# A change to a kernel

A Trainium2 kernel in raw Bass. Each change is traced through the code before it is run; then its result is given, and at the end why.

## The inputs

From the reference program:

~~~python
kernel_name = 'mk_hybrid_d1_jaxref_r8_c68f3c'
~~~

The reference program's inputs, by name, type and shape:

~~~text
L0_attn_a_x: float32 [4, 512, 128]
L0_attn_a_norm_w: float32 [2, 128]
L0_attn_a_in_proj_w: float32 [2, 512, 128]
L0_attn_a_conv_w: float32 [2, 256, 4]
L0_attn_a_conv_b: float32 [2, 256]
L0_attn_a_x_proj_w: float32 [2, 40, 256]
L0_attn_a_dt_w: float32 [2, 256, 8]
L0_attn_a_dt_b: float32 [2, 256]
L0_attn_a_A_log: float32 [2, 256, 16]
L0_attn_a_Dp: float32 [2, 256]
L0_attn_a_out_w: float32 [2, 128, 256]
L0_attn_b_Wq: float32 [128, 64]
L0_attn_b_Wk: float32 [128, 64]
L0_attn_b_Wg1: float32 [128, 16]
L0_attn_b_Wg2: float32 [16, 64]
L0_attn_b_Wv: float32 [128, 128]
L0_attn_b_Wg: float32 [128, 128]
L0_attn_b_bg: float32 [128]
L0_attn_b_Wo: float32 [128, 128]
L0_ffn_gate_w: float32 [8, 128]
L0_ffn_w1: float32 [8, 128, 512]
L0_ffn_b1: float32 [8, 512]
L0_ffn_w2: float32 [8, 512, 128]
L0_ffn_b2: float32 [8, 128]
~~~

## The kernel

This version passes the check below. Parts that the changes do not touch are left out, as marked.

~~~python
from contextlib import ExitStack
import numpy as np
import concourse.bass as bass
from concourse import mybir
P = 128
D = 128
B, SEQ = 4, 512
TOK = B * SEQ
NCH = 4
CH = TOK // NCH
LAYERS = 2
HALVES = 2
NST = 16
DTR = 8
# ... lines 15 to 17 left out
SPAN = 64
UNITS = TOK // SPAN
UPB = SEQ // SPAN
GRP = 4
# ... lines 22 to 47 left out
XW = 3 * 2 * NST + DTR
# ... lines 49 to 52 left out
def build(nc, io):
    with ExitStack() as ctx:
# ... lines 55 to 57 left out
        def sem(name):
            if name not in sems:
                sems[name] = ctx.enter_context(nc.semaphore(name))
            return sems[name]
        X = sb("X", [P, TOK])
        F = sb("F", [P, 8 * TOK])
        BIG = sb("BIG", [P, 12 * TOK])
        STK = sb("STK", [P, TOK], BF16)
        SEL = sb("SEL", [P, NST, P], BF16)
        AUX = sb("AUX", [P, TOK])
        WIN = sb("WIN", [P, LAYERS, 4 * P])
        XPW = sb("XPW", [P, LAYERS, HALVES, XW])
# ... lines 70 to 72 left out
        CST = sb("CST", [P, NCONST, P])
# ... lines 74 to 77 left out
        PS = ctx.enter_context(nc.psum_tensor("PS", [P, 8, CH], F32))
        ident = CST[:, C_ID, :]
# ... lines 80 to 86 left out
        def small(name, k=0):
            return SMT[:, SM[name] + k:SM[name] + k + 1]
        def ch(ap, c):
            return ap[:, c * CH:(c + 1) * CH]
        def flat(ap):
            return ap.rearrange("p a b -> p (a b)")
        xs = F[:, 0:2 * TOK].rearrange("p (m t) -> p m t", m=HALVES)
        zs = F[:, 2 * TOK:4 * TOK].rearrange("p (m t) -> p m t", m=HALVES)
        delta = F[:, 4 * TOK:6 * TOK].rearrange("p (m t) -> p m t", m=HALVES)
        u = F[:, 6 * TOK:8 * TOK].rearrange("p (m t) -> p m t", m=HALVES)
        Y = u
        def slot(par, k):
            return BIG[:, (9 * par + k) * 1024:(9 * par + k + 1) * 1024].rearrange("p (m t) -> p m t", m=HALVES)
# ... lines 100 to 105 stand in the diff
        state = BIG[:, 16384:18432].rearrange("p (m n t) -> p m n t", m=HALVES, n=NST)
        prod = [BIG[:, 18432 + k * 2048:20480 + k * 2048].rearrange("p (m n t) -> p m n t", m=HALVES, n=NST) for k in (0, 1)]
        rbm = [BIG[0:SPAN + NST, 22528 + k * 1024:23552 + k * 1024] for k in (0, 1)]
        ut = [AUX[0:SPAN + NST, k * 256:(k + 1) * 256] for k in (0, 1)]
        us = [AUX[:, 512 + k * 128:640 + k * 128].rearrange("p (m t) -> p m t", m=HALVES) for k in (0, 1)]
# ... lines 111 to 116 stand in the diff
        xdisp = F[:, 6144:6144 + SLOTS]
        hid = [F[:, 8704 + k * FJ * CAP:8704 + (k + 1) * FJ * CAP].rearrange("p (j s) -> p j s", j=FJ) for k in (0, 1)]
        xtok = F[:, 11264:11264 + TOK].rearrange("p (k d) -> p k d", d=P)
        fetched = F[:, 13312:13312 + TOK].rearrange("p (k d) -> p k d", d=P)
        diag = tile(3).rearrange("p (k d) -> p k d", d=P)
        B2R = STK[:, :].bitcast(F32).rearrange("p (e d) -> p e d", e=EXP)
# ... lines 123 to 159 left out
        def norm_act(act, k):
# ... lines 161 to 170 left out
            for c in range(NCH):
                act.wait_ge(sem("var_ps"), NCH * k + c + 1)
                nc.scalar.activation(ch(rs, c), PS[:, 4 + c, :], ACT.Ln, bias=eps_col).then_inc(sem("log_var"), 1)
            for c in range(NCH):
                act.wait_ge(sem("log_var"), NCH * k + c + 1)
                nc.scalar.activation(ch(rs, c), ch(rs, c), ACT.Exp, scale=-0.5).then_inc(sem("rstd"), 1)
        def norm_dve(dve, k):
            src, dst, xc, _, rs = norm_buffers(k)
            centre, w = NORMS[k]
            if centre:
                for c in range(NCH):
                    dve.wait_ge(sem("mean_ps"), NCH * centred_before(k) + c + 1)
                    nc.vector.tensor_tensor(ch(xc, c), ch(src, c), PS[:, c, :], ALU.subtract).then_inc(sem("centred"), 1)
            for c in range(NCH):
                dve.wait_ge(sem("rstd"), NCH * k + c + 1)
                if centre:
                    dve.wait_ge(sem("centred"), NCH * centred_before(k) + c + 1)
                    nc.vector.tensor_tensor(ch(dst, c), ch(xc, c), ch(rs, c), ALU.mult).then_inc(sem("norm_out"), 1)
                else:
                    nc.vector.scalar_tensor_tensor(out=ch(dst, c), in0=ch(src, c), scalar=small("norm_w", w),
                                                   in1=ch(rs, c), op0=ALU.mult, op1=ALU.mult).then_inc(sem("norm_out"), 1)
# ... lines 192 to 197 left out
        def _(sp):
            sp.dma_start(CST[:, :, :], io["consts"]).then_inc(sem("consts_loaded"), 16)
            sp.dma_start(X[:, :], io["x"]).then_inc(sem("x_loaded"), 16)
            sp.dma_start(SMT[:, :], io["small"]).then_inc(sem("small_loaded"), 16)
            sp.dma_start(WIN[:, :, :], io["w_in"]).then_inc(sem("mamba_loaded"), 16)
            sp.dma_start(XPW[:, :, :, :], io["w_x"]).then_inc(sem("mamba_loaded"), 16)
            sp.dma_start(DTW[96:96 + DTR + 1, :, :], io["w_dt"]).then_inc(sem("mamba_loaded"), 16)
            sp.dma_start(WOUT[:, :, :, :], io["w_out"]).then_inc(sem("mamba_loaded"), 16)
            sp.dma_start(F[0:96, 0:NST * P], io["sel"]).then_inc(sem("sel_loaded"), 16)
            sp.wait_ge(sem("zeros"), 1)
            for k in (0, 1):
                sp.dma_start(slots_in[k].rearrange("(p r) d -> p (r d)", p=P),
                             F[:, 6144:6144 + SLOTS]).then_inc(sem("slots_zeroed"), 16)
            for L in range(LAYERS):
# ... lines 212 to 218 stand in the diff
            sp.dma_start(W2[:, :, :, :], io["w2"]).then_inc(sem("experts_loaded"), 16)
            sp.dma_start(flat(B2R), io["b2"]).then_inc(sem("b2_loaded"), 16)
            for k in (0, 1):
                sp.wait_ge(sem("scattered"), 16 * NBLK * (k + 1))
                for e in range(EXP):
                    sp.dma_start(rows_in[:, NT * e:NT * e + 2, :],
                                 slots_in[k][e * CAP:e * CAP + 256, :].rearrange("(j p) d -> p j d", p=P)
                                 ).then_inc(sem(f"rows_loaded{e}"), 16)
                    sp.dma_start(rows_in[0:64, NT * e + 2, :],
                                 slots_in[k][e * CAP + 256:(e + 1) * CAP, :]).then_inc(sem(f"rows_loaded{e}"), 16)
                for e in range(EXP):
                    sp.wait_ge(sem("rows_made"), NT * (EXP * k + e + 1))
                    sp.dma_start(slots_out[k][e * CAP:e * CAP + 256, :].rearrange("(j p) d -> p j d", p=P),
# ... lines 232 to 234 left out
                if k == 0:
                    sp.dma_start(GW, io["w_gla"]).then_inc(sem("gla_loaded"), 16)
                    sp.dma_start(GC, io["gla_consts"]).then_inc(sem("gla_loaded"), 16)
            for c in range(NCH):
                sp.wait_ge(sem("moe_added"), NCH + c + 1)
                sp.dma_start(io["out"][:, c * CH:(c + 1) * CH], ch(X[:, :], c)).then_inc(sem("out_stored"), 16)
            sp.wait_ge(sem("slots_zeroed"), 32)
            sp.wait_ge(sem("rows_stored"), 16 * 2 * EXP * 2)
            sp.wait_ge(sem("out_stored"), 16 * NCH)
        @block.gpsimd
        def _(pool):
# ... lines 246 to 248 left out
            nc.gpsimd.tensor_copy(flat(SEL[0:96, :, :]), F[0:96, 0:NST * P]).then_inc(sem("sel_ready"), 1)
            for L in range(LAYERS):
                if L == 0:
                    pool.wait_ge(sem("norm_out"), norm_done(0))
                else:
                    pool.wait_ge(sem("state1"), L * UNITS)
                for par in (0, 1):
                    nc.gpsimd.memset(xpad(par)[:, :, 0:KCONV - 1], 0.0).then_inc(sem("pads_set"), 1)
                    pool.wait_ge(sem("pads_set"), 4 * L + 2 * par + 1)
                    nc.gpsimd.memset(rank(par)[96:P, :], 1.0).then_inc(sem("pads_set"), 1)
# ... lines 259 to 264 stand in the diff
                        pool.wait_ge(sem("ut_ps"), U0 + base + s - 1)
                    at = (base + s) * SPAN
                    sl = slice(at, at + SPAN) if isinstance(at, int) else bass.ds(at, SPAN)
                    nc.gpsimd.tensor_tensor(us[s % 2], delta[:, :, sl], xs[:, :, sl], ALU.mult).then_inc(sem("us_ready"), 1)
                def rows_of_b(s, base):
                    if not (isinstance(base, int) and base + s < 2):
                        pool.wait_ge(sem("v1_ps"), U0 + base + s - 1)
                        pool.wait_ge(sem("ut_ps"), U0 + base + s)
                    row = bt[:, base + s, :] if isinstance(base, int) else bt[:, bass.ds(base + s, 1), :].rearrange("p a n -> p (a n)")
                    nc.gpsimd.tensor_tensor(rbm[s % 2][0:SPAN, :].rearrange("p (n t) -> p n t", n=NST),
                                            CST[0:SPAN, C_MASK, 0:SPAN].unsqueeze(1).to_broadcast([SPAN, NST, SPAN]),
                                            row.unsqueeze(2).to_broadcast([SPAN, NST, SPAN]),
                                            ALU.mult).then_inc(sem("rb_ready"), 1)
# ... lines 278 to 300 stand in the diff
                    for s in range(2, UPB + 2):
                        pool_slot(s, UPB * b)
                for s in range(2, UPB):
                    pool_slot(s, UNITS - UPB, s + 2 < UPB)
                fold(UPB - 1, UNITS - UPB)
            for k in (0, 1):
                pool.wait_ge(sem("slots_zeroed"), 32)
                for t in range(NBLK):
# ... lines 309 to 311 left out
                    nc.gpsimd.indirect_dma_start(
                        out=slots_in[k], out_offset=bass.IndirectOffsetOnAxis(ap=IDX[:, 0, t:t + 1], axis=0),
# ... lines 314 to 322 left out
        def _(act):
            chain = [0]
            def link(ins):
                chain[0] += 1
                ins.then_inc(sem("act_chain"), 1)
                act.wait_ge(sem("act_chain"), chain[0])
# ... lines 329 to 331 left out
            nc.scalar.activation(flat(NEGA[:, :, :]), SMT[:, al:al + LAYERS * HALVES * NST], ACT.Exp).then_inc(sem("a_exp"), 1)
            norm_act(act, 0)
            for L in range(LAYERS):
                norm_act(act, 1 + L)
                act.wait_ge(sem("pads_set"), 4 * (L + 1))
                if L == 0:
# ... lines 338 to 351 stand in the diff
                            act.wait_ge(sem("inproj_ps"), 4 * q + m + 1)
# ... lines 353 to 379 stand in the diff
                        m, n = divmod(8 * part + j, NST)
                        sl = slice(tok0, tok0 + GRP * SPAN) if isinstance(tok0, int) else bass.ds(tok0, GRP * SPAN)
                        ins = nc.scalar.activation(
                            dec[gpar][:, m, :, n, 1:SPAN],
                            delta[:, m, sl].rearrange("p (j t) -> p j t", j=GRP)[:, :, 1:SPAN],
                            ACT.Exp, scale=NEGA[:, HALVES * L + m, n:n + 1])
                    if part == GRP - 1:
                        ins.then_inc(sem("decays_ready"), 1)
                def act_slot(s, base, group=True, turned=True):
                    if turned:
                        act.wait_ge(sem("ut_ps"), U0 + base + s + 3)
                        act.wait_ge(sem("v1_ps"), U0 + base + s + 1)
                        nc.scalar.activation(ut[s % 2], PS[0:SPAN + NST, 6, 0:256], ACT.Copy).then_inc(sem("ut_out"), 1)
                    if group:
                        g = s // GRP + 1
# ... lines 395 to 410 stand in the diff
                act_slot(0, 0)
                act_slot(1, 0)
                with act.Fori(0, B - 1) as b:
                    for s in range(2, UPB + 2):
# ... lines 415 to 422 stand in the diff
                nc.scalar.activation(RT[:, 1, :], RT[:, 0, :], ACT.Exp).then_inc(sem("route_exp"), 1)
                for c in range(NCH):
                    act.wait_ge(sem("rows_ps"), NCH * k + c + 1)
                    nc.scalar.activation(flat(xtok[:, 4 * c:4 * c + 4, :]), PS[:, 4 + c, :], ACT.Copy
                                         ).then_inc(sem("token_rows"), 1)
                for e in range(EXP):
                    for j in range(FJ):
# ... lines 430 to 432 left out
                        nc.scalar.activation(hid[e % 2][:, j, :], PS[:, 2 + j, 0:CAP], ACT.Relu,
                                             bias=small("b1", FJ * e + j)).then_inc(sem("hidden"), 1)
# ... lines 435 to 438 left out
            nc.scalar.activation(tile(5)[0:16, :], flat(PS[0:16, 0:4, :]), ACT.Copy).then_inc(sem("rank16"), 1)
# ... lines 440 to 444 left out
            nc.scalar.activation(tile(1)[0:kr, :], tile(0)[0:kr, :], ACT.Ln, bias=1.0).then_inc(sem("kg_log"), 1)
            act.wait_ge(sem("log_gate"), 1)
            nc.scalar.activation(tile(0)[0:kr, :], tile(2)[0:kr, :], ACT.Exp, scale=1.0 / 16).then_inc(sem("gla_decay"), 1)
            for c in range(NCH):
                act.wait_ge(sem("gate_ps"), c + 1)
                nc.scalar.activation(ch(xs[:, 0, :], c), PS[:, c, :], ACT.Silu, bias=small("bg")).then_inc(sem("gate_out"), 1)
            for i in range(2 * GT):
# ... lines 452 to 454 left out
                if i % GT == GT - 1:
                    th = i // GT
                    act.wait_ge(sem("o_ps"), th + 1)
                    nc.scalar.activation(tile(6)[:, th * QTOK:(th + 1) * QTOK], flat(PS[:, 6:8, :]), ACT.Copy
# ... lines 459 to 462 left out
        def _(dve):
            chain = [0]
            def link(ins):
                chain[0] += 1
                ins.then_inc(sem("dve_chain"), 1)
                dve.wait_ge(sem("dve_chain"), chain[0])
# ... lines 469 to 493 stand in the diff
                        if c >= 2:
                            dve.wait_ge(sem("xs_ready"), q - 1)
                        for j in range(KCONV):
                            for m in range(HALVES):
                                if j == 0:
                                    dve.wait_ge(sem("xb_out"), HALVES * q + m + 1)
                                tap = xpad(c % 2)[:, m, j:j + SEQ]
                                acc = slot(c % 2, 0)[:, m, :]
                                w = small("conv_w", KCONV * (HALVES * L + m) + j)
                                if j == 0:
                                    ins = nc.vector.tensor_scalar(acc, tap, w, small("conv_b", HALVES * L + m), ALU.mult, ALU.add)
                                else:
                                    ins = nc.vector.scalar_tensor_tensor(out=acc, in0=tap, scalar=w, in1=acc, op0=ALU.mult, op1=ALU.add)
                                if j < KCONV - 1:
                                    taps[0] += 1
                                    ins.then_inc(sem("taps"), 1)
                            if j < KCONV - 1:
                                dve.wait_ge(sem("taps"), taps[0])
# ... lines 512 to 529 stand in the diff
                        a0[:, m, :, 0:UNITS],
# ... lines 531 to 538 stand in the diff
                U0 = L * UNITS
                def dve_slot(s, base, groups):
                    par = s % 2
                    if s % GRP == 0 or (isinstance(base, int) and base + s == 0):
                        dve.wait_ge(sem("decays_ready"), (U0 + s) // GRP + 1 + groups)
                    if not (isinstance(base, int) and base + s == 0):
                        dve.wait_ge(sem("readout"), U0 + base + s)
                    for m in range(HALVES):
                        dve.wait_ge(sem(f"v{m}_ps"), U0 + base + s + 1)
                        nc.vector.tensor_tensor_scan(
                            state[:, m].rearrange("p n t -> p (n t)"),
                            dec[s // GRP % 2][:, m, s % GRP].rearrange("p n t -> p (n t)"),
                            flat(PS[:, 2 * m:2 * m + 2, :]), 0.0, ALU.mult, ALU.add).then_inc(sem(f"state{m}"), 1)
                    dve.wait_ge(sem("state0"), U0 + base + s + 1)
                    dve.wait_ge(sem("state1"), U0 + base + s + 1)
                    nxt = a0[:, :, :, base + s + 1] if isinstance(base, int) else a0[:, :, :, bass.ds(base + s + 1, 1)].rearrange("p m n i -> p m (n i)")
                    nc.vector.tensor_tensor(carry, nxt, state[:, :, :, SPAN - 1], ALU.mult).then_inc(sem("carried"), 1)
                    dve.wait_ge(sem("c_ps"), U0 + base + s + 1)
                    if not (isinstance(base, int) and base + s < 2):
                        dve.wait_ge(sem("y_ps"), U0 + base + s - 1)
# ... lines 559 to 564 stand in the diff
                    for s in range(2, UPB + 2):
# ... lines 566 to 580 stand in the diff
            dve.wait_ge(sem("x_again"), 16)
            dve.wait_ge(sem("outproj_added"), NCH * LAYERS)
            nc.vector.tensor_tensor(X[:, :], X[:, :], XN[:, :], ALU.add).then_inc(sem("stream_added"), 1)
            def by_block(ap):
                return ap.rearrange("p (b e) -> p b e", e=EXP)
            def over(ap):
                return ap.unsqueeze(2).to_broadcast([P, NBLK, EXP])
            def moe(k):
# ... lines 589 to 593 left out
                link(nc.vector.tensor_reduce(S[0], by_block(lg), AX.X, ALU.max))
                nc.vector.tensor_tensor(by_block(R[0]), by_block(lg), over(S[0]), ALU.subtract).then_inc(sem("shifted"), 1)
# ... lines 596 to 623 left out
                for t in range(NBLK):
                    nc.vector.tensor_scalar(diag[:, t, :], ident, S[7][:, t:t + 1], None, ALU.mult).then_inc(sem("diagonals"), 1)
# ... lines 626 to 631 left out
                for c in range(NCH):
                    dve.wait_ge(sem("moe_ps"), NCH * k + c + 1)
                    nc.vector.tensor_tensor(ch(X[:, :], c), ch(X[:, :], c), PS[:, 2 + c, :], ALU.add).then_inc(sem("moe_added"), 1)
            def made(k, e):
# ... lines 636 to 638 left out
                for i, (_, n) in enumerate(TILES):
                    nc.vector.tensor_tensor(rows_out[0:n, NT * e + i, :], PS[0:n, 6 + e % 2, i * P:(i + 1) * P],
                                            B2R[0:n, e, :], ALU.add).then_inc(sem("rows_made"), 1)
# ... lines 642 to 645 left out
            nc.vector.scalar_tensor_tensor(out=tile(2)[0:kr, :], in0=flat(PS[0:kr, 4:8, :]), scalar=0.0,
                                           in1=tile(1)[0:kr, :], op0=ALU.min, op1=ALU.subtract).then_inc(sem("log_gate"), 1)
            dve.wait_ge(sem("gla_decay"), 1)
            nc.vector.memset(tile(0)[0:kr, :].rearrange("p (s t) -> p s t", t=SEQ)[:, :, 0:1], 0.0).then_inc(sem("gla_decay0"), 1)
            for i in range(2 * GT):
# ... lines 651 to 656 left out
                nc.vector.scalar_tensor_tensor(out=kv, in0=flat(PS[:, 0:2, :]), scalar=DK ** -0.5, in1=vt,
                                               op0=ALU.mult, op1=ALU.mult).then_inc(sem("kv_done"), 1)
                dve.wait_ge(sem("decay_ps"), i + 1)
                dve.wait_ge(sem("kv_done"), i + 1)
                nc.vector.tensor_tensor_scan(st, flat(PS[:, 4:6, :]), kv, 0.0, ALU.mult, ALU.add).then_inc(sem("gla_state"), 1)
# ... lines 662 to 665 left out
                nc.vector.tensor_tensor(out, st, flat(PS[:, 0:2, :]), ALU.mult).then_inc(sem("qs_done"), 1)
# ... lines 667 to 669 left out
            for c in range(NCH):
                nc.vector.tensor_tensor(ch(xs[:, 1, :], c), ch(tile(6), c), ch(xs[:, 0, :], c), ALU.mult).then_inc(sem("o_gated"), 1)
            for c in range(NCH):
                dve.wait_ge(sem("attn_ps"), c + 1)
                nc.vector.tensor_tensor(ch(X[:, :], c), ch(X[:, :], c), PS[:, c, :], ALU.add).then_inc(sem("attn_added"), 1)
            moe(1)
        @block.tensor
        def _(pe):
            def mm(out, lhsT, rhs, start=True, stop=True):
                return nc.tensor.matmul(out, lhsT, rhs, start=start, stop=stop)
            pe.wait_ge(sem("consts_loaded"), 16)
            norm_pe(pe, 0)
            for L in range(LAYERS):
                norm_pe(pe, 1 + L)
# ... lines 684 to 706 stand in the diff
                        for m in range(2 * HALVES):
                            if c > 0:
                                if m < HALVES:
                                    pe.wait_ge(sem("xb_out"), HALVES * (q - 1) + m + 1)
                                else:
                                    pe.wait_ge(sem("z_out"), HALVES * (q - 1) + m - HALVES + 1)
# ... lines 713 to 728 stand in the diff
                    par = s % 2
                    pe.wait_ge(sem("us_ready"), U0 + base + s + 1)
                    if not (isinstance(base, int) and base + s == 0):
                        pe.wait_ge(sem("ut_out"), U0 + base + s)
                    if s % UPB == 0:
                        mm(PS[SPAN:SPAN + NST, 6, 0:256], zero_w, flat(CST[0:SPAN + NST, 0:2, :]))
                    else:
                        pe.wait_ge(sem("rb_ready"), U0 + base + s)
                        mm(PS[SPAN:SPAN + NST, 6, 0:256], rbm[1 - par].rearrange("p (n t) -> p n t", n=NST)[:, :, SPAN - 1],
                           ut[1 - par])
                    for m in range(HALVES):
# ... lines 740 to 750 stand in the diff
                    first = isinstance(base, int) and base + s == 0
                    pe.wait_ge(sem("ut_out"), U0 + base + s + 1)
                    pe.wait_ge(sem("rb_ready"), U0 + base + s + 1)
                    for m in range(HALVES):
                        if not first:
                            pe.wait_ge(sem(f"state{m}"), U0 + base + s)
                        for j in range(2):
                            nc.tensor.matmul(PS[:, 2 * m + j, :], ut[par][:, m * P:(m + 1) * P],
                                             rbm[par][:, j * CH:(j + 1) * CH], start=True, stop=False, skip_group_check=True)
                    pe.wait_ge(sem("carried"), U0 + L + base + s + 1)
                    for m in range(HALVES):
                        for j in range(2):
                            ins = nc.tensor.matmul(PS[:, 2 * m + j, :].rearrange("p (n t) -> p n t", t=SPAN)[:, :, 0], ident,
                                                   carry[:, m, 8 * j:8 * j + 8], start=False, stop=True, skip_group_check=True)
                        ins.then_inc(sem(f"v{m}_ps"), 1)
                    if not first:
                        pe.wait_ge(sem("readout"), U0 + base + s)
                    at = (base + s) * SPAN
                    sl = slice(at, at + SPAN) if isinstance(at, int) else bass.ds(at, SPAN)
# ... lines 770 to 772 left out
                    if not (isinstance(base, int) and base + s < 2):
# ... lines 774 to 779 left out
                pe_slot(1, 0)
                with pe.Fori(0, B - 1) as b:
                    for s in range(2, UPB + 2):
                        pe_slot(s, UPB * b)
                for s in range(2, UPB):
                    pe_slot(s, UNITS - UPB, s + 2 < UPB)
# ... lines 786 to 792 stand in the diff
            def moe(k):
                norm_pe(pe, 3 if k == 0 else 6)
                pe.wait_ge(sem("norm_out"), norm_done(3 if k == 0 else 6))
                for t in range(NBLK):
                    ins = mm(PS[:, 0, EXP * t:EXP * (t + 1)], XN[:, t * P:(t + 1) * P],
                             SMT[:, SM["gate"]:SM["gate"] + EXP])
                ins.then_inc(sem("logits_ps"), 1)
                for c in range(NCH):
                    for t in range(4):
                        ins = nc.tensor.transpose(PS[:, 4 + c, t * P:(t + 1) * P],
                                                  XN[:, (4 * c + t) * P:(4 * c + t + 1) * P], ident)
# ... lines 804 to 806 left out
                mm(PS[:, 2, 0:P], CST[:, C_ONE, :], RT[:, 3, :]).then_inc(sem("counts_ps"), 1)
# ... lines 808 to 846 left out
            for c in range(NCH):
                mm(PS[0:16, c, :], GW[:, GG1:GG1 + 16], ch(XN[:, :], c)).then_inc(sem("rank16_ps"), 1)
            pe.wait_ge(sem("rank16"), 1)
            for c in range(NCH):
                mm(PS[0:HEADS * DK, 4 + c, :], WG2[0:16, :], ch(tile(5)[0:16, :], c)).then_inc(sem("kg_ps"), 1)
            for c in range(NCH):
                mm(PS[:, c, :], GW[:, GG:GG + P], ch(XN[:, :], c)).then_inc(sem("gate_ps"), 1)
            pe.wait_ge(sem("gate_out"), NCH)
            pe.wait_ge(sem("gla_decay0"), 1)
            def part(i, bank, w0):
# ... lines 857 to 861 left out
            def read_out(i):
# ... lines 863 to 871 left out
                if g == GT - 1:
                    pe.wait_ge(sem("o_part"), i + 1)
                    nc.tensor.matmul(PS[:, 5, 0:2], ident, ident[:, 0:2], start=True, stop=True).then_inc(sem("o_ps"), 1)
            for i in range(2 * GT):
# ... lines 876 to 878 left out
                part(i, 2, GV).then_inc(sem("v_ps"), 1)
                if i >= 1:
                    pe.wait_ge(sem("qs_done"), i)
                part(i, 0, GK).then_inc(sem("k_ps"), 1)
# ... lines 883 to 887 left out
                part(i, 0, GQ).then_inc(sem("q_ps"), 1)
                read_out(i)
            norm_pe(pe, 5)
            for c in range(NCH):
                pe.wait_ge(sem("o_gated"), c + 1)
                mm(PS[:, c, :], GW[:, GO:GO + P], ch(xs[:, 1, :], c)).then_inc(sem("attn_ps"), 1)
# ... lines 894 to 922 left out
def kernel(**inputs):
# ... lines 924 to 927 left out
    at = {k[len("L0_attn_b_"):]: v for k, v in a.items() if k.startswith("L0_attn_b_")}
# ... lines 929 to 933 left out
    small = np.concatenate([
# ... lines 935 to 938 left out
    bc = xp[:, DTR:]
# ... lines 940 to 970 left out
~~~

## The check

Each version is built for the chip and then run in the instruction-level simulator with its race detector on. The run must end, and the outputs must be finite and agree with the reference within bounds. A version can fail by a data race, a semaphore race, a deadlock, NaN or inf, wrong values, a read of memory that it has not written, or a refusal by the build. The simulator fills memory that was never written with NaN and refuses most reads of bytes that still belong to an earlier tile.

## Change 1, to the kernel above

~~~diff
--- before.py
+++ after.py
@@ -100,6 +100,10 @@
         def xpad(par):
             return BIG[:, (9 * par + 7) * 1024:(9 * par + 7) * 1024 + HALVES * (SEQ + 3)].rearrange(
                 "p (m t) -> p m t", m=HALVES)
+        def split_rest(par):
+            return slot(par, 6)[0:96, 0, :]
+        def split_mid(par):
+            return slot(par, 5)[0:96, 0, :].bitcast(BF16)[:, 0:CH]
         def rank(par):
             return slot(par, 6)[:, 1, :]
         dec = [BIG[:, g * 8192:(g + 1) * 8192].rearrange("p (m j n t) -> p m j n t", m=HALVES, j=GRP, n=NST) for g in (0, 1)]
@@ -111,6 +115,8 @@
         bt = AUX[0:SPAN, 768:768 + UNITS * NST].rearrange("p (i n) -> p i n", n=NST)
         carry = AUX[:, 1280:1312].rearrange("p (m n) -> p m n", m=HALVES)
         zero_w = AUX[0:SPAN + NST, 1312:1328]
+        dp_diag = AUX[:, 1328:1328 + LAYERS * HALVES * P].rearrange("p (k d) -> p k d", d=P)
+        one_e = BIG[:, 18432:22528].rearrange("p (m t) -> p m t", m=HALVES)
         a0 = A0[:, :].rearrange("p (m n i) -> p m n i", m=HALVES, n=NST)
         rows_in = F[:, 0:EXP * NT * P].rearrange("p (k d) -> p k d", d=P)
         rows_out = F[:, 3072:3072 + EXP * NT * P].rearrange("p (k d) -> p k d", d=P)
@@ -212,7 +218,7 @@
                 sp.wait_ge(sem("inproj_ps"), 4 * NCH * (L + 1))
                 for k in (0, 1):
                     sp.dma_start(rbm[k][SPAN:SPAN + NST, :], io["momentum"]).then_inc(sem("momentum_rows"), 16)
-            sp.wait_ge(sem("y_out"), LAYERS * UNITS)
+            sp.wait_ge(sem("gated"), LAYERS * UNITS)
             sp.wait_ge(sem("state1"), LAYERS * UNITS)
             sp.dma_start(XN[:, :], io["x"]).then_inc(sem("x_again"), 16)
             sp.dma_start(W1[:, :, :], io["w1"]).then_inc(sem("experts_loaded"), 16)
@@ -259,6 +265,21 @@
                     pool.wait_ge(sem("pads_set"), 4 * L + 2 * par + 2)
                 if L == 0:
                     nc.gpsimd.memset(zero_w, 0.0).then_inc(sem("zero_set"), 1)
+                for c in range(NCH):
+                    q = NCH * L + c
+                    pool.wait_ge(sem("split_rest"), q + 1)
+                    rest, mid = split_rest(c % 2), split_mid(c % 2)
+                    part = slice(c * CH, (c + 1) * CH)
+                    nc.gpsimd.tensor_copy(mid, rest).then_inc(sem("split_mid"), 1)
+                    pool.wait_ge(sem("split_mid"), q + 1)
+                    nc.gpsimd.tensor_copy(STK[32:64, part], mid[32:64, :]).then_inc(sem("split_done"), 1)
+                    pool.wait_ge(sem("split_done"), 2 * q + 1)
+                    nc.gpsimd.tensor_tensor(STK[64:96, part], rest[64:96, :], mid[64:96, :], ALU.subtract).then_inc(sem("split_done"), 1)
+                    pool.wait_ge(sem("split_done"), 2 * q + 2)
+                for c in range(NCH):
+                    part = slice(c * CH, (c + 1) * CH)
+                    pool.wait_ge(sem("sp_low"), NCH * L + c + 1)
+                    nc.gpsimd.tensor_tensor(u[:, :, part], u[:, :, part], delta[:, :, part], ALU.subtract).then_inc(sem("sp_rest"), 1)
                 U0 = L * UNITS
                 def inputs_of(s, base):
                     if not (isinstance(base, int) and base + s < 2):
@@ -278,23 +299,20 @@
                 def fold(s, base):
                     p = prod[s % 2]
                     pool.wait_ge(sem("readout"), U0 + base + s + 1)
-                    for h in (8, 4):
-                        nc.gpsimd.tensor_tensor(p[:, :, 0:h, :], p[:, :, 0:h, :], p[:, :, h:2 * h, :], ALU.add
-                                                ).then_inc(sem("folded"), 1)
-                        if h == 8:
-                            pool.wait_ge(sem("folded"), 2 * (U0 + base + s) + 1)
+                    nc.gpsimd.tensor_tensor(p[:, :, 0:8, :], p[:, :, 0:8, :], p[:, :, 8:16, :], ALU.add).then_inc(sem("folded"), 1)
                 def pool_slot(s, base, more=True):
                     if more:
                         inputs_of(s + 2, base)
                         rows_of_b(s + 2, base)
                     if not (isinstance(base, int) and base + s == 0):
                         fold(s - 1, base)
-                pool.wait_ge(sem("delta_ready"), NCH * (L + 1))
                 pool.wait_ge(sem("bt_ready"), NCH * (L + 1))
                 pool.wait_ge(sem("inproj_ps"), 4 * NCH * (L + 1))
+                pool.wait_ge(sem("delta_ready"), NCH * L + 1)
                 for s in (0, 1):
                     inputs_of(s, 0)
                     rows_of_b(s, 0)
+                pool.wait_ge(sem("delta_ready"), NCH * (L + 1))
                 pool_slot(0, 0)
                 pool_slot(1, 0)
                 with pool.Fori(0, B - 1) as b:
@@ -338,14 +356,6 @@
                     act.wait_ge(sem("slots_zeroed"), 32)
                     act.wait_ge(sem("sel_ready"), 1)
                 for c in range(NCH + 1):
-                    if c > 0:
-                        q = NCH * L + c - 1
-                        par = (c - 1) % 2
-                        act.wait_ge(sem("xproj_ps"), q + 1)
-                        nc.scalar.activation(rank(par)[96:96 + DTR, :], PS[96:96 + DTR, 4, :], ACT.Copy).then_inc(sem("rank_ready"), 1)
-                        act.wait_ge(sem("bt_ps"), q + 1)
-                        nc.scalar.activation(flat(bt[:, UPB * (c - 1):UPB * c, :]), PS[0:SPAN, 5, 0:UPB * NST], ACT.Copy
-                                             ).then_inc(sem("bt_ready"), 1)
                     if c < NCH:
                         q = NCH * L + c
                         for m in range(HALVES):
@@ -353,27 +363,32 @@
                             if c >= 2:
                                 act.wait_ge(sem("conv_done"), q - 1)
                             nc.scalar.activation(xpad(c % 2)[:, m, KCONV - 1:], PS[:, m, :], ACT.Copy).then_inc(sem("xb_out"), 1)
-                    if c > 0:
-                        q = NCH * L + c - 1
-                        par = (c - 1) % 2
-                        act.wait_ge(sem("dt_ps"), q + 1)
-                        if c >= 3:
-                            act.wait_ge(sem("delta_ready"), q - 1)
-                        link(nc.scalar.activation(slot(par, 1), PS[:, 6:8, :], ACT.Abs))
-                        nc.scalar.activation(slot(par, 1), slot(par, 1), ACT.Exp, scale=-1.0).then_inc(sem("sp_e"), 1)
-                        act.wait_ge(sem("sp_u"), q + 1)
-                        link(nc.scalar.activation(slot(par, 3), slot(par, 2), ACT.Ln))
-                        nc.scalar.activation(slot(par, 4), slot(par, 3), ACT.Exp, scale=-1.0).then_inc(sem("sp_r"), 1)
-                    if c < NCH:
-                        q = NCH * L + c
                         for m in range(HALVES):
                             act.wait_ge(sem("inproj_ps"), 4 * q + HALVES + m + 1)
                             nc.scalar.activation(ch(zs[:, m, :], c), PS[:, HALVES + m, :], ACT.Silu).then_inc(sem("z_out"), 1)
-                        act.wait_ge(sem("conv_done"), q + 1)
+                    if c > 0:
+                        q = NCH * L + c - 1
+                        act.wait_ge(sem("xproj_ps"), q + 1)
+                        nc.scalar.activation(rank((c - 1) % 2)[96:96 + DTR, :], PS[96:96 + DTR, 4, :], ACT.Copy).then_inc(sem("rank_ready"), 1)
+                        act.wait_ge(sem("bt_ps"), q + 1)
+                        nc.scalar.activation(flat(bt[:, UPB * (c - 1):UPB * c, :]), PS[0:SPAN, 5, 0:UPB * NST], ACT.Copy
+                                             ).then_inc(sem("bt_ready"), 1)
+                        act.wait_ge(sem("dt_ps"), q + 1)
+                        nc.scalar.activation(delta[:, :, (c - 1) * CH:c * CH], PS[:, 6:8, :], ACT.Abs).then_inc(sem("sp_abs"), 1)
+                    if c < NCH:
+                        act.wait_ge(sem("conv_done"), NCH * L + c + 1)
                         nc.scalar.activation(xs[:, :, c * CH:(c + 1) * CH], slot(c % 2, 0), ACT.Silu).then_inc(sem("xs_ready"), 1)
-                act.wait_ge(sem("a0_arg"), L + 1)
-                nc.scalar.activation(a0[:, :, :, 0:UNITS], a0[:, :, :, 0:UNITS], ACT.Exp).then_inc(sem("a0_exp"), 1)
+                for c in range(NCH):
+                    part = slice(c * CH, (c + 1) * CH)
+                    act.wait_ge(sem("sp_abs"), NCH * L + c + 1)
+                    nc.scalar.activation(delta[:, :, part], delta[:, :, part], ACT.Exp, scale=-1.0).then_inc(sem("sp_e"), 1)
+                for c in range(NCH):
+                    part = slice(c * CH, (c + 1) * CH)
+                    act.wait_ge(sem("sp_u"), NCH * L + c + 1)
+                    act.wait_ge(sem("sp_low"), NCH * L + c + 1)
+                    nc.scalar.activation(one_e[:, :, part], one_e[:, :, part], ACT.Ln).then_inc(sem("sp_log"), 1)
                 act.wait_ge(sem("dec_zeroed"), L + 1)
+                act.wait_ge(sem("delta_ready"), NCH * L + 1)
                 U0 = L * UNITS
                 def decays(gpar, part, tok0):
                     for j in range(8):
@@ -395,16 +410,10 @@
                         if s % GRP == 0 and not (isinstance(base, int) and base + s < GRP):
                             act.wait_ge(sem("state1"), U0 + base + s)
                         decays(g % 2, s % GRP, base * SPAN + g * GRP * SPAN)
-                    if not (isinstance(base, int) and base + s < 2):
-                        sum_out(s - 2, base)
-                def sum_out(s, base):
-                    act.wait_ge(sem("y_ps"), U0 + base + s + 1)
-                    at = (base + s) * SPAN
-                    sl = slice(at, at + SPAN) if isinstance(at, int) else bass.ds(at, SPAN)
-                    nc.scalar.activation(Y[:, :, sl], PS[:, 7, 0:2 * SPAN].rearrange("p (m t) -> p m t", m=HALVES), ACT.Copy
-                                         ).then_inc(sem("y_out"), 1)
                 for part in range(GRP):
                     decays(0, part, 0)
+                act.wait_ge(sem("a0_arg"), L + 1)
+                nc.scalar.activation(a0[:, :, :, 0:UNITS], a0[:, :, :, 0:UNITS], ACT.Exp).then_inc(sem("a0_exp"), 1)
                 for i in (0, 1):
                     act.wait_ge(sem("ut_ps"), U0 + i + 1)
                     nc.scalar.activation(ut[i], PS[0:SPAN + NST, 6, 0:256], ACT.Copy).then_inc(sem("ut_out"), 1)
@@ -415,8 +424,6 @@
                         act_slot(s, UPB * b)
                 for s in range(2, UPB):
                     act_slot(s, UNITS - UPB, s < GRP, s + 2 < UPB)
-                sum_out(UPB - 2, UNITS - UPB)
-                sum_out(UPB - 1, UNITS - UPB)
             def moe(k):
                 norm_act(act, 3 if k == 0 else 6)
                 act.wait_ge(sem("shifted"), k + 1)
@@ -469,25 +476,13 @@
             taps = [0]
             dve.wait_ge(sem("a_exp"), 1)
             nc.vector.tensor_scalar(flat(NEGA[:, :, :]), flat(NEGA[:, :, :]), -1.0, None, ALU.mult).then_inc(sem("nega"), 1)
+            dve.wait_ge(sem("consts_loaded"), 16)
+            for k in range(LAYERS * HALVES):
+                nc.vector.tensor_scalar(dp_diag[:, k, :], ident, small("dp", k), None, ALU.mult).then_inc(sem("dp_ready"), 1)
             norm_dve(dve, 0)
             for L in range(LAYERS):
                 norm_dve(dve, 1 + L)
                 for c in range(NCH + 1):
-                    if c > 0:
-                        q = NCH * L + c - 1
-                        par = (c - 1) % 2
-                        dve.wait_ge(sem("xproj_ps"), q + 1)
-                        bc = PS[0:96, 4, :]
-                        rest = slot(par, 6)[0:96, 0, :]
-                        mid = slot(par, 5)[0:96, 0, :].bitcast(BF16)[:, 0:CH]
-                        part = slice((c - 1) * CH, c * CH)
-                        link(nc.vector.tensor_copy(STK[0:96, part], bc))
-                        nc.vector.tensor_tensor(rest, bc, STK[0:96, part], ALU.subtract).then_inc(sem("split_read"), 1)
-                        dve.wait_ge(sem("split_read"), q + 1)
-                        link(nc.vector.tensor_copy(mid, rest))
-                        nc.vector.tensor_copy(STK[32:64, part], mid[32:64, :])
-                        nc.vector.tensor_tensor(STK[64:96, part], rest[64:96, :], mid[64:96, :], ALU.subtract).then_inc(sem("split_done"), 1)
-                        dve.wait_ge(sem("split_done"), q + 1)
                     if c < NCH:
                         q = NCH * L + c
                         dve.wait_ge(sem("pads_set"), 4 * (L + 1))
@@ -512,18 +507,34 @@
                         ins.then_inc(sem("conv_done"), 1)
                     if c > 0:
                         q = NCH * L + c - 1
-                        par = (c - 1) % 2
-                        e, one_e, ln_u, inv_u, low = (slot(par, k) for k in range(1, 6))
-                        dve.wait_ge(sem("sp_e"), q + 1)
-                        nc.vector.tensor_scalar(one_e, e, 1.0, None, ALU.add).then_inc(sem("sp_u"), 1)
-                        dve.wait_ge(sem("sp_u"), q + 1)
-                        link(nc.vector.scalar_tensor_tensor(out=low, in0=one_e, scalar=-1.0, in1=e,
-                                                            op0=ALU.add, op1=ALU.subtract))
-                        dve.wait_ge(sem("sp_r"), q + 1)
-                        link(nc.vector.tensor_tensor(low, low, inv_u, ALU.mult))
-                        link(nc.vector.tensor_tensor(low, ln_u, low, ALU.subtract))
-                        nc.vector.scalar_tensor_tensor(out=delta[:, :, (c - 1) * CH:c * CH], in0=PS[:, 6:8, :], scalar=0.0, in1=low,
-                                                       op0=ALU.max, op1=ALU.add).then_inc(sem("delta_ready"), 1)
+                        part = slice((c - 1) * CH, c * CH)
+                        dve.wait_ge(sem("xproj_ps"), q + 1)
+                        bc = PS[0:96, 4, :]
+                        if c >= 3:
+                            dve.wait_ge(sem("split_done"), 2 * (q - 1))
+                        link(nc.vector.tensor_copy(STK[0:96, part], bc))
+                        nc.vector.tensor_tensor(split_rest((c - 1) % 2), bc, STK[0:96, part], ALU.subtract).then_inc(sem("split_rest"), 1)
+                        dve.wait_ge(sem("sp_abs"), q + 1)
+                        nc.vector.tensor_scalar(u[:, :, part], PS[:, 6:8, :], 0.0, None, ALU.max).then_inc(sem("sp_max"), 1)
+                dve.wait_ge(sem("split_done"), 2 * NCH * (L + 1))
+                dve.wait_ge(sem("xs_ready"), NCH * (L + 1))
+                dve.wait_ge(sem("dt_ps"), NCH * (L + 1))
+                nc.vector.memset(BIG[:, 0:16384].rearrange("p (s t) -> p s t", t=SPAN)[:, :, 0:1], 0.0).then_inc(sem("dec_zeroed"), 1)
+                nc.vector.memset(carry, 0.0).then_inc(sem("carried"), 1)
+                for c in range(NCH):
+                    q = NCH * L + c
+                    part = slice(c * CH, (c + 1) * CH)
+                    dve.wait_ge(sem("sp_e"), q + 1)
+                    nc.vector.tensor_scalar(one_e[:, :, part], delta[:, :, part], 1.0, None, ALU.add).then_inc(sem("sp_u"), 1)
+                    dve.wait_ge(sem("sp_u"), q + 1)
+                    nc.vector.scalar_tensor_tensor(out=delta[:, :, part], in0=one_e[:, :, part], scalar=-1.0, in1=delta[:, :, part],
+                                                   op0=ALU.add, op1=ALU.subtract).then_inc(sem("sp_low"), 1)
+                for c in range(NCH):
+                    q = NCH * L + c
+                    part = slice(c * CH, (c + 1) * CH)
+                    dve.wait_ge(sem("sp_log"), q + 1)
+                    dve.wait_ge(sem("sp_rest"), q + 1)
+                    nc.vector.tensor_tensor(delta[:, :, part], one_e[:, :, part], u[:, :, part], ALU.add).then_inc(sem("delta_ready"), 1)
                 dve.wait_ge(sem("delta_ready"), NCH * (L + 1))
                 for m in range(HALVES):
                     ins = nc.vector.tensor_tensor(
@@ -531,8 +542,6 @@
                         delta[:, m, :].rearrange("p (i t) -> p i t", t=SPAN)[:, :, 0].unsqueeze(1).to_broadcast([P, NST, UNITS]),
                         NEGA[:, HALVES * L + m, :].unsqueeze(2).to_broadcast([P, NST, UNITS]), ALU.mult)
                 ins.then_inc(sem("a0_arg"), 1)
-                nc.vector.memset(BIG[:, 0:16384].rearrange("p (s t) -> p s t", t=SPAN)[:, :, 0:1], 0.0).then_inc(sem("dec_zeroed"), 1)
-                nc.vector.memset(carry, 0.0).then_inc(sem("carried"), 1)
                 dve.wait_ge(sem("a0_exp"), L + 1)
                 nc.vector.memset(a0[:, :, :, 0:UNITS + 1:UPB], 0.0).then_inc(sem("a0_ready"), 1)
                 dve.wait_ge(sem("a0_ready"), L + 1)
@@ -559,6 +568,14 @@
                     nc.vector.tensor_tensor(prod[par].rearrange("p m n t -> p m (n t)"), state.rearrange("p m n t -> p m (n t)"),
                                             flat(PS[:, 4:6, :]).unsqueeze(1).to_broadcast([P, HALVES, NST * SPAN]),
                                             ALU.mult).then_inc(sem("readout"), 1)
+                    if not (isinstance(base, int) and base + s < 2):
+                        gate(s - 2, base)
+                def gate(s, base):
+                    dve.wait_ge(sem("y_ps"), U0 + base + s + 1)
+                    at = (base + s) * SPAN
+                    sl = slice(at, at + SPAN) if isinstance(at, int) else bass.ds(at, SPAN)
+                    nc.vector.tensor_tensor(Y[:, :, sl], PS[:, 7, 0:2 * SPAN].rearrange("p (m t) -> p m t", m=HALVES), zs[:, :, sl],
+                                            ALU.mult).then_inc(sem("gated"), 1)
                 dve_slot(0, 0, 0)
                 dve_slot(1, 0, 0)
                 with dve.Fori(0, B - 1) as b:
@@ -566,15 +583,8 @@
                         dve_slot(s, UPB * b, UPB // GRP * b)
                 for s in range(2, UPB):
                     dve_slot(s, UNITS - UPB, (UNITS - UPB) // GRP)
-                for c in range(NCH):
-                    dve.wait_ge(sem("y_out"), U0 + UPB * (c + 1))
-                    part = slice(c * CH, (c + 1) * CH)
-                    for m in range(HALVES):
-                        yt = Y[:, m, part]
-                        ins = nc.vector.scalar_tensor_tensor(out=yt, in0=xs[:, m, part], scalar=small("dp", HALVES * L + m),
-                                                             in1=yt, op0=ALU.mult, op1=ALU.add)
-                    link(ins)
-                    nc.vector.tensor_tensor(Y[:, :, part], Y[:, :, part], zs[:, :, part], ALU.mult).then_inc(sem("gated"), 1)
+                gate(UPB - 2, UNITS - UPB)
+                gate(UPB - 1, UNITS - UPB)
                 for c in range(NCH):
                     dve.wait_ge(sem("outproj_ps"), NCH * L + c + 1)
                     nc.vector.tensor_tensor(ch(X[:, :], c), ch(X[:, :], c), PS[:, c, :], ALU.add).then_inc(sem("outproj_added"), 1)
@@ -684,23 +694,6 @@
                 if L == 0:
                     pe.wait_ge(sem("mamba_loaded"), 64)
                 for c in range(NCH + 1):
-                    if c > 0:
-                        q = NCH * L + c - 1
-                        part = slice((c - 1) * CH, c * CH)
-                        pe.wait_ge(sem("xs_ready"), q + 1)
-                        if q % NCH:
-                            pe.wait_ge(sem("rank_ready"), q)
-                            pe.wait_ge(sem("split_read"), q)
-                            pe.wait_ge(sem("bt_ready"), q)
-                        for m in range(HALVES):
-                            ins = mm(PS[0:XW, 4, :], XPW[:, L, m, :], xs[:, m, part], m == 0, m == HALVES - 1)
-                        ins.then_inc(sem("xproj_ps"), 1)
-                        for k in range(UPB):
-                            at = (c - 1) * CH + k * SPAN
-                            for m in range(HALVES):
-                                ins = mm(PS[0:SPAN, 5, k * NST:(k + 1) * NST], xs[:, m, at:at + SPAN], XPW[:, L, m, 0:NST],
-                                         m == 0, m == HALVES - 1)
-                        ins.then_inc(sem("bt_ps"), 1)
                     if c < NCH:
                         q = NCH * L + c
                         pe.wait_ge(sem("norm_out"), norm_done(1 + L, c))
@@ -713,16 +706,34 @@
                             mm(PS[:, m, :], WIN[:, L, m * P:(m + 1) * P], ch(XN, c)).then_inc(sem("inproj_ps"), 1)
                     if c > 0:
                         q = NCH * L + c - 1
+                        part = slice((c - 1) * CH, c * CH)
+                        pe.wait_ge(sem("xs_ready"), q + 1)
+                        if q % NCH:
+                            pe.wait_ge(sem("rank_ready"), q)
+                            pe.wait_ge(sem("split_rest"), q)
+                            pe.wait_ge(sem("bt_ready"), q)
+                        for m in range(HALVES):
+                            ins = mm(PS[0:XW, 4, :], XPW[:, L, m, :], xs[:, m, part], m == 0, m == HALVES - 1)
+                        ins.then_inc(sem("xproj_ps"), 1)
+                        for k in range(UPB):
+                            at = (c - 1) * CH + k * SPAN
+                            for m in range(HALVES):
+                                ins = mm(PS[0:SPAN, 5, k * NST:(k + 1) * NST], xs[:, m, at:at + SPAN], XPW[:, L, m, 0:NST],
+                                         m == 0, m == HALVES - 1)
+                        ins.then_inc(sem("bt_ps"), 1)
                         pe.wait_ge(sem("rank_ready"), q + 1)
                         if q % NCH:
-                            pe.wait_ge(sem("delta_ready"), q)
+                            pe.wait_ge(sem("sp_abs"), q)
+                            pe.wait_ge(sem("sp_max"), q)
                         for m in range(HALVES):
                             ins = mm(PS[:, 6 + m, :], DTW[96:96 + DTR + 1, L, m * P:(m + 1) * P], rank((c - 1) % 2)[96:96 + DTR + 1, :])
                         ins.then_inc(sem("dt_ps"), 1)
-                pe.wait_ge(sem("split_done"), NCH * (L + 1))
+                pe.wait_ge(sem("split_done"), 2 * NCH * (L + 1))
                 pe.wait_ge(sem("sel_ready"), 1)
                 pe.wait_ge(sem("zero_set"), 1)
-                pe.wait_ge(sem("delta_ready"), NCH * (L + 1))
+                pe.wait_ge(sem("sp_abs"), NCH * (L + 1))
+                pe.wait_ge(sem("sp_max"), NCH * (L + 1))
+                pe.wait_ge(sem("dp_ready"), LAYERS * HALVES)
                 pe.wait_ge(sem("momentum_rows"), 32 * (L + 1))
                 U0 = L * UNITS
                 def turn(s, base):
@@ -740,11 +751,17 @@
                         ins = nc.tensor.transpose(PS[0:SPAN, 6, m * P:(m + 1) * P], us[par][:, m, :], ident)
                     ins.then_inc(sem("ut_ps"), 1)
                 def sum_y(s, base):
-                    pe.wait_ge(sem("folded"), 2 * (U0 + base + s) + 2)
+                    pe.wait_ge(sem("folded"), U0 + base + s + 1)
                     if not (isinstance(base, int) and base + s == 0):
-                        pe.wait_ge(sem("y_out"), U0 + base + s)
-                    for n in range(4):
-                        ins = mm(PS[:, 7, 0:2 * SPAN], ident, prod[s % 2][:, :, n, :], n == 0, n == 3)
+                        pe.wait_ge(sem("gated"), U0 + base + s)
+                    for n in range(8):
+                        ins = mm(PS[:, 7, 0:2 * SPAN], ident, prod[s % 2][:, :, n, :], n == 0, n == 7)
+                        if n == 0:
+                            at = (base + s) * SPAN
+                            sl = slice(at, at + SPAN) if isinstance(at, int) else bass.ds(at, SPAN)
+                            for m in range(HALVES):
+                                nc.tensor.matmul(PS[:, 7, m * SPAN:(m + 1) * SPAN], dp_diag[:, HALVES * L + m, :], xs[:, m, sl],
+                                                 start=False, stop=False, skip_group_check=True)
                     ins.then_inc(sem("y_ps"), 1)
                 def pe_slot(s, base, turned=True):
                     par = s % 2
@@ -786,7 +803,7 @@
                 sum_y(UPB - 2, UNITS - UPB)
                 sum_y(UPB - 1, UNITS - UPB)
                 for c in range(NCH):
-                    pe.wait_ge(sem("gated"), NCH * L + c + 1)
+                    pe.wait_ge(sem("gated"), U0 + UPB * (c + 1))
                     for m in range(HALVES):
                         ins = mm(PS[:, c, :], WOUT[:, L, m, :], Y[:, m, c * CH:(c + 1) * CH], m == 0, m == HALVES - 1)
                     ins.then_inc(sem("outproj_ps"), 1)
~~~

### Trace

1. The diff, in order.
- New views `split_rest(par)` (slot 6, half 0, 96 partitions), `split_mid(par)` (slot 5 as bf16), `dp_diag` = AUX 1328:1840, `one_e` = BIG 18432:22528 (the `prod` bytes).
- SP: `y_out` becomes `gated`, count LAYERS*UNITS.
- Pool: the split of B/C moves here (`split_mid`, `split_done` twice per chunk); `u -= delta` (`sp_rest`); `fold` is one add; the `delta_ready` wait is split in two.
- ACT: order inside the chunk loop; Abs into `delta`, then Exp and Ln loops; `a0_exp` after the first decays; `sum_out` removed.
- DVE: builds `dp_diag`; softplus pieces in `u`, `one_e`, `delta`; `dec_zeroed` and the `carry` memset move up; `gate` replaces the final loop.
- PE: xproj after inproj; new waits; `sum_y` has 8 matmuls plus two with `dp_diag` in bank 7; outproj waits on `gated`.

2. Sizes. AUX has 2048 columns; 1328 + 2·2·128 = 1840, after `zero_w` (1312:1328). Slots end at 18·1024 = 18432, so `one_e` touches no slot and ends where `rbm` begins, 22528. No tensor grows.

3. `dp_diag`: are its inputs present? DVE waits `consts_loaded` for `ident`. For `small("dp", k)`, it waited `a_exp`, produced by an ACT instruction that itself reads SMT, so the load precedes it if ACT's left-out wait is on `small_loaded`; the NEGA path already rests on that. PE waits `dp_ready` ≥ 4. Could a norm overwrite AUX? `norm_buffers` is left out. `zero_w` sits in the adjacent columns, is set once at L = 0 and is used in layer 1, which argues against norms 1 and 2 using AUX; norm 0 stays unseen.

4. Chunk loop, deadlock. Trip c=0: PE inproj(0); ACT xb(0), z(0), waits conv_done 1; DVE conv(0); ACT xs(0). Trip 1: PE inproj(1) needs xb and z counts of 2, met by trip 0; then xproj(0) needs xs_ready 1. ACT does xb(1), z(1), then rank(0), bt(0); PE dt(0) needs rank_ready 1; ACT Abs(0). DVE conv(1) needs only xb_out(1), then the split of chunk 0, then `sp_abs` 1, max(0). ACT xs(1) needs conv_done 2, already issued ahead of DVE's split. Trip 2: xproj(1) needs rank_ready, split_rest and bt_ready of 1; dt(1) needs sp_abs 1 and sp_max 1, all from trip 1. Trip 4 has only the c>0 parts. Every wait points to earlier work.

5. PSUM in that loop. Bank 4: ACT reads partitions 96:104 while DVE reads 0:96. The Trainium skill (PSUM) says different quadrants of one bank do not collide; 0:96 is quadrants 0 to 2 and 96 starts quadrant 3. Banks 6 and 7: ACT Abs, then DVE max after `sp_abs` q+1, so the two readers are ordered; PE dt(q) waits for both of chunk q−1. Before turning, PE waits both at 4(L+1).

6. The split on Pool. DVE writes STK[0:96] and `split_rest` (STK copy linked), inc `split_rest`. Pool waits q+1, copies mid, waits `split_mid` q+1, writes STK[32:64], then STK[64:96] = rest − mid, each with a wait. All operands are SBUF, so Pool may touch them. Reuse of rest at c=3 (q=2 in layer 0): DVE waits `split_done` ≥ 2, which is both increments of chunk 0. At c=4, q=3: ≥ 4. Layer 1, q=6: ≥ 10, five chunks, 0 to 4: right. PE's 2·NCH·(L+1) matches 8 and 16. Readers of STK rows 0:32 are covered because `split_done` follows `split_rest`.

7. Is the early `dec_zeroed` memset over BIG 0:16384 safe? Live there are `slot 0` (read by ACT: `xs_ready` 4(L+1)), rank (read by PE: `dt_ps`), rest and mid (Pool: `split_done`), and xpad(0) (read by conv, before `xs_ready`). All four waits stand right before it. ACT decays wait on `dec_zeroed`. `carry`: PE's last layer-0 read precedes outproj, which DVE waited for. Count: memset gives U0+L+1, as PE expects for slot 0.

8. Softplus chain for one chunk. ACT Exp waits `sp_abs`; DVE one_e = e+1 waits `sp_e`; low = (one_e−1)−e waits `sp_u` and overwrites `delta`; ACT Ln waits `sp_u` and `sp_low`, so DVE has finished reading one_e. Pool u −= delta waits `sp_low`; the u maximum came earlier on DVE's in-order queue. DVE's final add waits `sp_log` and `sp_rest`, so Pool is done with the low part before `delta` is overwritten. Circular? ACT runs all Exp before any Ln, DVE all lows before any sum, Pool splits then rests: none.

9. Values: delta = max(x,0) − low + ln(1+e). The division of low by 1+e is dropped; low is a rounding remainder, about 1e-7 where 1+e is not near 1. For e far below 1e-7, ln gives 0 and −low gives e, as wanted. Harmless.

10. Are `delta` and `u` bytes free at the first write? In layer 0 `delta` begins at F 8192, inside the zero source 6144:6144+SLOTS, but ACT waits `slots_zeroed` 32 before its loop. `u` is Y: layer 0's outproj is awaited by DVE before layer 1. Later gate writes to Y come after all `sp_rest` waits. `one_e` as `prod`: the first readout follows all `delta_ready`; layer 0's last `prod` read is before y_ps, then gated.

11. Early starters. ACT decays(0, part, 0) covers tokens 0 to 255, chunk 0, with `delta_ready` 4L+1. Pool inputs for slots 0 and 1 cover tokens 0 to 127, also chunk 0; later ones follow the full wait. act_slot decays follow `a0_arg`, which follows all of delta. NEGA's sign flip precedes delta_ready on DVE. `a0_exp` now follows decays that do not need it, so no cycle.

12. Readout chain. `fold` gives one increment per slot; `sum_y` waits U0+base+s+1: agrees. Matmuls n=0 to 7 cover the folded half. After n=0 with start, the two `dp_diag` matmuls write columns 0:64 and 64:128 with start=False, where bits are set, so they add dp·xs; n=7 closes. A diagonal is its own transpose. xs is finished and stable until the next layer's norm.

13. Slots by hand. The placement of `sum_y(s-2)` in `pe_slot` is in left-out lines, but the tail calls for UPB−2 and UPB−1 imply it. Slot 2: DVE readout(2) waits y_ps U0+1, PE sum_y(0) needs folded 1, and Pool folds 0 in pool_slot(1). gate(0) follows. Middle, slot 10: sum_y(8) waits gated U0+8, meaning slots 0 to 7; gate(7) is in dve_slot(9). It needs y_ps 8 from pe_slot(9). Last: sum_y(30) needs gate(29) of dve_slot(31); sum_y(31) needs the tail gate(30); gate(31) ends. Bank 7 is never written while DVE reads it, since PE waits `gated`. `prod` reuse is held by readout's y_ps wait.

14. `gate` reads one PSUM tensor and one SBUF tensor, within the skill's limit for VectorE. Outproj chunk c waits gated U0+8(c+1), its eight slots. PE reaches it after sum_y(31), so banks 0 to 3 are no longer being scanned. No printed line still waits on `y_out`, `sp_r` or `split_read`.

15. Weighing. No fault found. The riskiest new access is the moved memset over the slots, closed by `dve.wait_ge(sem("dt_ps"), NCH * (L + 1))` and its three neighbours. What remains is unseen use of AUX 1328:1840 in norm 0. The forecast is that the check passes.

Verdict before the run: it passes the check (chance of passing: 80 in 100).

### Result

The version passed the check.

## Why change 1 passed

A near version failed with a data race:

~~~text
PsumBankConflict: PSUM bank conflict (core 0): DVE READ(PS) and the earlier Activation READ(PS) both use PSUM bank 6, partitions 0-31, and nothing orders them: the earlier instruction is Activation instruction #37 and engine DVE is only synchronized with Activation instructions through #35.
Prior Instruction I-1182 : ACT Activation wait:S[dt_ps]>=1 out=[dt.float32@F_set+8192:[[16384, 128], [2048, 2], [1, 512]]] in=[dt.float32@PS_set+3072:[[4096, 128], [1, 1024]], 0, 1, 0] func=ActivationFunctionType.Abs  update:S[sp_abs]++1
[cut]
~~~

From that version to this one:

~~~diff
--- before.py
+++ after.py
@@ -276,4 +276,5 @@
                     pool.wait_ge(sem("split_done"), 2 * q + 1)
                     nc.gpsimd.tensor_tensor(STK[64:96, part], rest[64:96, :], mid[64:96, :], ALU.subtract).then_inc(sem("split_done"), 1)
+                    pool.wait_ge(sem("split_done"), 2 * q + 2)
                 for c in range(NCH):
                     part = slice(c * CH, (c + 1) * CH)
@@ -514,5 +515,5 @@
                         link(nc.vector.tensor_copy(STK[0:96, part], bc))
                         nc.vector.tensor_tensor(split_rest((c - 1) % 2), bc, STK[0:96, part], ALU.subtract).then_inc(sem("split_rest"), 1)
-                        dve.wait_ge(sem("dt_ps"), q + 1)
+                        dve.wait_ge(sem("sp_abs"), q + 1)
                         nc.vector.tensor_scalar(u[:, :, part], PS[:, 6:8, :], 0.0, None, ALU.max).then_inc(sem("sp_max"), 1)
                 dve.wait_ge(sem("split_done"), 2 * NCH * (L + 1))
~~~

The easiest place to break is the pair of reads of `PS[:, 6:8, :]`. ACT takes `ACT.Abs` of it into `delta`; DVE takes `ALU.max` with 0.0 of it into `u`. Both need only the matmul result, so a wait on `dt_ps` looks sufficient for each. It orders them against PE but not against each other.

The line that keeps it right is `dve.wait_ge(sem("sp_abs"), q + 1)`: DVE reads only after ACT's Abs has completed. PE then waits for both `sp_abs` and `sp_max` at q before writing those banks again.

The near version had `dve.wait_ge(sem("dt_ps"), q + 1)` there. Its message names a DVE read and the earlier Activation Abs, waiting `S[dt_ps]>=1` and reading `PS_set+3072`, which is 6·512, the start of bank 6. The DVE side is given only as `READ(PS)`; it is likely the `ALU.max`.

The deciding rule is in the message and agrees with the Trainium skill's PSUM page: two engines may not access one bank and quadrant at once, even when both only read. That page measures ScalarE-read with VectorE-read raising the collision, with mostly wrong data for colliding readers. The near version was not run on a chip.

The trace in hindsight. Step 5 decided it: "ACT Abs, then DVE max after `sp_abs` q+1, so the two readers are ordered" is exactly the pair that failed in the near version.

Step 7 is false in "All four waits stand right before it": three waits stand there, on `split_done`, `xs_ready` and `dt_ps`. `xpad(0)` is covered through `xs_ready`. Step 15 repeats it with "its three neighbours"; there are two. It also ranks that memset as riskiest, above the bank 6 and 7 reads.

Step 3 rested on the left-out `norm_buffers` and ACT wait, and step 13 on the left-out `sum_y` call. The pass settles these doubts for the simulator.

To carry over. When a change makes two engines read the same PSUM bank and quadrant, check for a wait that orders one reader after the other; a wait by each on the PE result orders neither against the other.
